# A change to a kernel

A Trainium2 kernel in raw Bass. Each change is traced through the code before it is run; then its result is given, and at the end why.

## The inputs

From the reference program:

~~~python
kernel_name = 'mk_adaln_d1_jaxref_r8_4c14a4'
~~~

The reference program's inputs, by name, type and shape:

~~~text
L0_attn_x: float32 [8, 256, 128]
L0_attn_w_down_q: float32 [64, 128]
L0_attn_w_down_kv: float32 [64, 128]
L0_attn_w_up_q: float32 [1024, 64]
L0_attn_w_up_k: float32 [1024, 64]
L0_attn_w_up_v: float32 [1024, 64]
L0_attn_w_out: float32 [128, 1024]
L0_attn_ln_scale: float32 [128]
L0_attn_ln_bias: float32 [128]
L0_ffn_gate_w: float32 [64, 128]
L0_ffn_gate_bias: float32 [64]
L0_ffn_eg_w: float32 [64, 64, 128]
L0_ffn_eu_w: float32 [64, 64, 128]
L0_ffn_ed_w: float32 [64, 128, 64]
L0_ffn_sg_w: float32 [128, 128]
L0_ffn_su_w: float32 [128, 128]
L0_ffn_sd_w: float32 [128, 128]
L0_c: float32 [8, 128]
L0_wmod: float32 [128, 768]
~~~

## The kernel

This version passes the check below. Parts that the changes do not touch are left out, as marked.

~~~python
# ... lines 1 to 4 stand in the diff
F32 = mybir.dt.float32
F32R = mybir.dt.float32r
ALU = mybir.AluOpType
ACT = mybir.ActivationFunctionType
AX = mybir.AxisListType
ds = bass.ds
P = 128
B, SEQ, D = 8, 256, 128
T = B * SEQ
NT = T // P
CH = 512
NCH = T // CH
H, DH, DL = 16, 64, 64
NP = H // 2
E, INTER, K_EXP = 64, 64, 6
G, K_GRP = 8, 4
NPAIR = 1 + E // 2
WCOL = 512
WVAL = 384
LN_EPS = 1e-5
QK_SCALE = DH ** -0.5
TAKEN = -3e38
FILLER = -2e38
SWAP = [i ^ 1 for i in range(32)]
def bcast(ap, axis, n):
    return ap.unsqueeze(axis).to_broadcast([*ap.shape[:axis], n, *ap.shape[axis:]])
def wait(eng, sem, value):
    if isinstance(value, int) and value <= 0:
        return
    eng.wait_ge(sem, value)
def chunks(eng):
    yield 0
    with eng.Fori(1, NCH - 1) as c:
        yield c
# ... lines 39 to 45 stand in the diff
    for b in batches(eng):
        for j in range(NP):
            yield b * NP + j, b, j
def later(b, j, by):
    if j + by < 0:
        return None if isinstance(b, int) and b == 0 else (b - 1, j + by + NP)
# ... lines 52 to 57 stand in the diff
    with eng.Fori(1, (NPAIR - 1) // 2) as i:
        yield 2 * i, 0, i + 1
        yield 2 * i + 1, 1, i + 2
    yield NPAIR - 1, 0, None
# ... lines 62 to 68 stand in the diff
            return ctx.enter_context(nc.semaphore(name))
        x_sb = sb("x_sb", [P, NT, D])
        mod = sb("mod", [P, B, 6, D])
        ident = sb("ident", [P, P])
        gate_w = sb("gate_w", [P, E])
        gate_b = sb("gate_b", [P, E])
# ... lines 75 to 110 stand in the diff
            row_sum = [asb(f"row_sum{i}", [P, 4]) for i in range(2)]
# ... lines 112 to 142 stand in the diff
            h_hi = [msb(f"h_hi{i}", [P, CH], F32R) for i in range(4)]
            h_lo = [msb(f"h_lo{i}", [P, CH], F32R) for i in range(4)]
            y_t = [msb(f"y_t{i}", [P, CH]) for i in range(2)]
            y = [msb(f"y{i}", [P, 4, D]) for i in range(2)]
        ps = ctx.enter_context(nc.psum_tensor("ps", [P, 8, CH], F32))
        up_ps = [ps[:, i, :] for i in range(2)]
        s_ps = ps[:, 2:4, :].rearrange("p h (c k) -> p (h c) k", c=2)
# ... lines 150 to 155 stand in the diff
        in_names = ("x", "c_t", "w_mod", "w_down", "w_up", "wv_diag", "wo_t", "ln_col", "rope",
                    "ident", "gate_w", "gate_b")
        in_x = [sem(f"in_x{c}") for c in range(NCH)]
        in_s = {n: sem("in_" + n) for n in in_names[1:]}
        in_w = [sem("in_w_even"), sem("in_w_odd")]
        (c_silu, c_spread, mod_mm, mod_copied, mod_one, w_up_split_hi, w_up_split,
         wvo_mm, wvo_ready) = map(sem, (
# ... lines 163 to 168 left out
        up_mm, scaled_ready, swap_ready, sin_done, qk_ready, s_mm, max_ready, neg_ready, exp_done, \
            inv_ready, probs0_ready, probs1_ready, t_mm, t0_copied, t1_copied, kv_ready, pv_mm, mix_ready, fin_mm, \
            fin_copied, gated, x2_ready = map(sem, (
# ... lines 172 to 174 left out
        rs_a, rs_b, rs_c = ([sem(f"var_{k}"), sem(f"rstd_{k}")] for k in "abc")
        half_ready, sign_ready, size_ready, gate_ready = map(sem, (
            "half_ready", "sign_ready", "size_ready", "gate_ready"))
# ... lines 178 to 190 stand in the diff
                "silu_ready", "hu_ready", "he_ready", "hhi_ready", "hlo_ready", "down_mm"))
        yt_ready, y_mm, y_gated, y_ready, stored = map(sem, (
# ... lines 193 to 195 left out
        def _(sp):
            sp.dma_start(c_t[:, :], io["c_t"]).then_inc(in_s["c_t"], 16)
# ... lines 198 to 201 left out
            for name, tile in (("ident", ident), ("ln_col", ln_col), ("w_down", w_down), ("w_up", w_up),
                               ("rope", rope), ("wv_diag", wv_diag), ("wo_t", wo_t),
                               ("gate_w", gate_w)):
# ... lines 205 to 217 left out
        def _(pe):
            pe.wait_ge(c_spread, 1)
            pe.wait_ge(in_s["w_mod"], 16)
            for b in range(B):
                mm = pe.matmul(ps[:, b // 2, (b % 2) * 2 * D:(b % 2 + 1) * 2 * D], c_rep[:, b, :],
# ... lines 223 to 266 left out
            def score(n, b, j):
                pe.wait_ge(qk_ready, n + 1)
                for h in range(2):
                    wait(pe, exp_done, 4 * n - 2 + 2 * h)
                    r = slice(DH * h, DH * (h + 1))
                    for qh in range(2):
                        mm = pe.matmul(s_ps[:, 2 * h + qh, :], qk[j % 4][r, qh * P:(qh + 1) * P],
                                       qk[j % 4][r, SEQ:2 * SEQ], start=True, stop=True)
                    mm.then_inc(s_mm, 1)
            def turn(n, b, j):
                for h in range(2):
                    pe.wait_ge((probs0_ready, probs1_ready)[h], 2 * n + 2 if h == 0 else n + 1)
                    wait(pe, (t0_copied, t1_copied)[h], n)
                    for kh in range(2):
                        for qh in range(2):
                            at = kh * SEQ + qh * P
                            mm = pe.transpose(t_ps[h][:, at:at + P],
                                              probs[j % 2][:, 2 * h + qh, kh * P:(kh + 1) * P], ident[:, :])
                    mm.then_inc(t_mm, 1)
            def mix(n, b, j):
# ... lines 287 to 290 left out
                for kh in range(2):
                    for h in range(2):
                        mm = pe.matmul(o_ps[DL * h:DL * (h + 1), 0:SEQ], kv_now[:, kh, :],
                                       probs_t[j % 2][:, h, kh * SEQ:(kh + 1) * SEQ],
                                       start=(kh == 0), stop=(kh == 1))
                mm.then_inc(pv_mm, 1)
            def finish(n, b, j):
                pe.wait_ge(mix_ready, n + 1)
                if j == 0:
                    wait(pe, fin_copied, b)
                for qh in range(2):
                    mm = pe.matmul(f_ps[:, qh * D:(qh + 1) * D], mix_t[j % 2][:, qh * P:(qh + 1) * P],
# ... lines 303 to 333 stand in the diff
                                   start=(k == 0), stop=(k == 2))
                return mm
            def down(u, c, par, first, last):
                pe.wait_ge(hlo_ready, u + 1)
                wcols = slice(256, 384)
                for a, x, k in ((w_hi, h_hi, 0), (w_hi, h_lo, 1), (w_lo, h_hi, 2)):
# ... lines 340 to 374 stand in the diff
            for c in range(NCH):
                pe.wait_ge(yt_ready, c + 1)
                for k in range(4):
                    mm = pe.transpose(ps[:, c, k * P:(k + 1) * P], y_t[c % 2][:, k * P:(k + 1) * P],
                                      ident[:, :])
# ... lines 380 to 400 stand in the diff
            dve.tensor_copy(c_rep[:, :, :], c_t[:, :].unsqueeze(2).to_broadcast([P, B, P])
                            ).then_inc(c_spread, 1)
            dve.wait_ge(mod_copied, B // 2)
            dve.tensor_scalar(mod[:, :, 1, :], mod[:, :, 1, :], 1.0, None, ALU.add).then_inc(mod_one, 1)
            for c in range(NCH):
                dve.wait_ge(in_x[c], 16)
            dve.wait_ge(mod_one, 1)
# ... lines 408 to 446 left out
            for i, a in enumerate((2, 5)):
# ... lines 448 to 451 left out
                dve.scalar_tensor_tensor(gate_size[:, :, :], gate, 4.0, gate_sign[:, :, :], ALU.mult,
                                         ALU.mult).then_inc(size_ready, 1)
                dve.wait_ge(size_ready, i + 1)
# ... lines 455 to 460 stand in the diff
                wait(dve, qk_ready, n - 1)
                dve.tensor_tensor(scaled[j % 2][:, :].rearrange("p (a t) -> p a t", a=2),
                                  up_ps[j % 2].rearrange("p (a t) -> p a t", a=2),
                                  bcast(rope[:, 0, :], 1, 2), ALU.mult).then_inc(scaled_ready, 1)
# ... lines 465 to 474 left out
            def invert(n, b, j):
# ... lines 476 to 478 left out
                for i in range(2):
                    dve.tensor_scalar(probs[j % 2][:, i, :], probs[j % 2][:, i, :],
                                      inv_sum[j % 2][:, i:i + 1], None, ALU.mult).then_inc(probs0_ready, 1)
            def copy_t0(n, b, j):
                dve.wait_ge(t_mm, 2 * n + 1)
                wait(dve, pv_mm, n - 1)
                dve.tensor_copy(probs_t[j % 2][:, 0, :], t_ps[0]).then_inc(t0_copied, 1)
            def output(b):
                dve.wait_ge(fin_mm, NP * b + NP)
# ... lines 488 to 578 stand in the diff
            for p, par, loads in pairs(dve):
                for c in range(NCH):
                    u = p * NCH + c
                    if c == 2 and loads is not None:
                        wait(dve, down_mm, NCH * p)
                        round_weights(1 - par, 16 * loads)
                    dve.wait_ge(upx_mm, u + 1)
# ... lines 586 to 601 stand in the diff
                dve.tensor_tensor(y[c % 2][:, :, :].rearrange("p (b t) d -> p b t d", t=2),
                                  ps[:, c, :].rearrange("p (b t d) -> p b t d", t=2, d=D),
# ... lines 604 to 606 left out
                dve.tensor_tensor(y[c % 2][:, :, :], y[c % 2][:, :, :], x_sb[:, 4 * c:4 * c + 4, :],
                                  ALU.add).then_inc(y_ready, 1)
        @block.scalar
        def _(act):
# ... lines 611 to 623 left out
            for c in chunks(act):
                act.wait_ge(hT_mm, c + 1)
                wait(act, lat_mm, c)
                act.activation(hT[:, :], ps[:, 0, :], ACT.Identity, bias=ln_col[:, 1:2],
                               scale=ln_col[:, 0:1]).then_inc(hT_ready, 1)
# ... lines 629 to 642 left out
            def copy_t1(n, b, j):
                act.wait_ge(t_mm, 2 * n + 2)
                wait(act, pv_mm, n - 1)
                act.copy(probs_t[j % 2][:, 1, :], t_ps[1]).then_inc(t1_copied, 1)
            def copy_mix(n, b, j):
# ... lines 648 to 667 stand in the diff
                act.activation(silu_g[c][:, :], ring(u, c, 0), ACT.Silu).then_inc(silu_ready, 1)
            def split_high(u, c):
                act.wait_ge(he_ready, u + 1)
                wait(act, down_mm, u - 3)
                act.copy(h_hi[c][:, :], h_e[c][:, :]).then_inc(hhi_ready, 1)
# ... lines 673 to 685 stand in the diff
                wait(act, y_mm, c - 1)
                act.copy(y_t[c % 2][:, :], acc[c]).then_inc(yt_ready, 1)
# ... lines 688 to 702 stand in the diff
                inverse_root(rs_b, 4, c)
            pool.wait_ge(in_s["rope"], 16)
            def rotate(n, b, j):
                pool.wait_ge(swap_ready, n + 1)
                sw = swapped[j % 2][:, :].rearrange("p (a t) -> p a t", a=2)
                pool.tensor_tensor(sw, sw, bcast(rope[:, 1, :], 1, 2), ALU.mult).then_inc(sin_done, 1)
# ... lines 709 to 713 left out
            def normalise(n, b, j):
                pool.wait_ge(inv_ready, n + 1)
                pool.tensor_tensor(probs[j % 2][:, 2:4, :], probs[j % 2][:, 2:4, :],
                                   inv_sum[j % 2][:, 2:4].unsqueeze(2).to_broadcast([P, 2, SEQ]), ALU.mult
                                   ).then_inc(probs1_ready, 1)
            def latents_now(n, b, j):
                if j == 0:
                    wait(pool, pv_mm, n)
                    copy(kv_now[:, :, :].rearrange("p a d -> p (a d)"),
                         ckv_tok[:, ds(b * 2, 2), :].rearrange("p a d -> p (a d)")).then_inc(kv_ready, 1)
            def residual(b):
                pool.wait_ge(gate_ready, 1)
                pool.wait_ge(fin_copied, b + 1)
                pool.tensor_tensor(att_y[:, :, :], att_y[:, :, :],
                                   mod[:, ds(b, 1), 2, :].to_broadcast([P, 2, D]), ALU.mult
                                   ).then_inc(gated, 1)
# ... lines 730 to 735 stand in the diff
            for n, b, j in steps(pool):
                for stage, by in ((rotate, 3), (latents_now, 0), (normalise, 1)):
# ... lines 738 to 771 stand in the diff
def rope_tables():
    inv = 1.0 / 10000.0 ** (np.arange(0, DH, 2, dtype=np.float32) / DH)
# ... lines 774 to 810 left out
        at = slice(WVAL + INTER * (e % 2), WVAL + INTER * (e % 2 + 1))
# ... lines 812 to 825 left out
~~~

## The check

Each version is built for the chip and then run in the instruction-level simulator with its race detector on. The run must end, and the outputs must be finite and agree with the reference within bounds. A version can fail by a data race, a semaphore race, a deadlock, NaN or inf, wrong values, a read of memory that it has not written, or a refusal by the build. The simulator fills memory that was never written with NaN and refuses most reads of bytes that still belong to an earlier tile.

## Change 1, to the kernel above

~~~diff
--- before.py
+++ after.py
@@ -1,4 +1,5 @@
 from contextlib import ExitStack
+from itertools import count
 import numpy as np
 import concourse.bass as bass
 from concourse import mybir
@@ -39,7 +40,8 @@
     yield NCH - 1
 def batches(eng):
     yield 0
-    with eng.Fori(1, B - 1) as b:
+    yield 1
+    with eng.Fori(2, B - 1) as b:
         yield b
     yield B - 1
 def steps(eng):
@@ -52,6 +54,8 @@
     if j + by >= NP:
         return None if isinstance(b, int) and b == B - 1 else (b + 1, j + by - NP)
     return b, j + by
+def behind(b, by):
+    return not isinstance(b, int) or b >= by
 def pairs(eng):
     yield 0, 0, 1
     yield 1, 1, 2
@@ -62,7 +66,7 @@
 def adaln_kernel(nc, io, out):
     ctx = ExitStack()
     with ctx:
-        attn_mem, moe_mem = ExitStack(), ExitStack()
+        attn_mem, ahead_mem, moe_mem = ExitStack(), ExitStack(), ExitStack()
         def sb(name, shape, dt=F32, where=ctx):
             return where.enter_context(nc.sbuf_tensor(name, shape, dt))
         def sem(name):
@@ -75,36 +79,58 @@
         w_raw = [sb(f"w_raw{i}", [P, WCOL]) for i in range(2)]
         w_hi = [sb(f"w_hi{i}", [P, WCOL], F32R) for i in range(2)]
         w_lo = [sb(f"w_lo{i}", [P, WCOL], F32R) for i in range(2)]
-        stats = sb("stats", [P, 8, 6])
-        mv = sb("mv", [P, 8, 2])
-        var_eps = sb("var_eps", [P, 8])
-        rstd = sb("rstd", [P, 8])
-        unused = sb("unused", [P, 1])
+        ones = sb("ones", [P, CH], F32R)
+        stats = sb("stats", [P, 10, 6])
+        mv = sb("mv", [P, 10, 2])
+        var_eps = sb("var_eps", [P, 10])
+        rstd = sb("rstd", [P, 10])
+        unused = sb("unused", [P, P])
+        unused_pool = sb("unused_pool", [P, 1])
         one = sb("one", [P, 1])
-        minus_half = sb("minus_half", [P, 8])
+        minus_half = sb("minus_half", [P, 4])
+        h2_hi = sb("h2_hi", [P, T], F32R)
+        h2_lo = sb("h2_lo", [P, T], F32R)
+        comb_s = sb("comb_s", [P, T], F32R)
+        h2_now = sb("h2_now", [P, 2, D])
+        h2t_now = sb("h2t_now", [P, SEQ])
+        scores = sb("scores", [P, 2, E + 8])
+        chosen = sb("chosen", [P, 2, E + 8])
+        grp = sb("grp", [P, 2, 2 * G])
+        grp_chosen = sb("grp_chosen", [P, 2, 2 * G])
+        grp_top = sb("grp_top", [P, 2, 8])
+        grp_mask = sb("grp_mask", [P, 2, G])
+        exp_top = sb("exp_top", [P, 2, 8])
+        comb = sb("comb", [P, 2, E])
+        comb_sum = sb("comb_sum", [P, 2])
+        comb_inv = sb("comb_inv", [P, 2])
+        comb_2 = sb("comb_2", [P, 2, 2 * E])
+        combt_now = sb("combt_now", [P, SEQ])
         with attn_mem:
-            def asb(name, shape, dt=F32):
-                return sb(name, shape, dt, attn_mem)
-            h0 = asb("h0", [P, NT, D])
+            def asb(name, shape, dt=F32, where=attn_mem):
+                return sb(name, shape, dt, where)
             cq = asb("cq", [P, T], F32R)
             ckv = asb("ckv", [P, T], F32R)
             ckv_tok = asb("ckv_tok", [P, NT, DL])
+            w_up_hi = asb("w_up_hi", [P, 2, H * DH], F32R)
+            w_up_lo = asb("w_up_lo", [P, 2, H * DH], F32R)
+            w_vo = asb("w_vo", [P, NP, D])
+            h0 = asb("h0", [P, NT, D])
             hT = asb("hT", [P, CH])
             hn = asb("hn", [P, 4, D])
-            w_down = asb("w_down", [P, 2, 2 * DL])
-            w_up = asb("w_up", [P, 2, H * DH])
-            w_up_hi = asb("w_up_hi", [P, 2, H * DH], F32R)
-            w_up_lo = asb("w_up_lo", [P, 2, H * DH], F32R)
-            wv_diag = asb("wv_diag", [P, NP, P])
-            wo_t = asb("wo_t", [P, NP, D])
-            w_vo = asb("w_vo", [P, NP, D])
-            ln_col = asb("ln_col", [P, 2])
-            c_t = asb("c_t", [P, B])
-            c_rep = asb("c_rep", [P, B, P])
-            w_mod = asb("w_mod", [P, 6 * D])
             rope = asb("rope", [P, 2, SEQ])
+            with ahead_mem:
+                w_down = asb("w_down", [P, 2, 2 * DL], where=ahead_mem)
+                w_up = asb("w_up", [P, 2, H * DH], where=ahead_mem)
+                wv_diag = asb("wv_diag", [P, NP, P], where=ahead_mem)
+                wo_t = asb("wo_t", [P, NP, D], where=ahead_mem)
+                ln_col = asb("ln_col", [P, 2], where=ahead_mem)
+                c_t = asb("c_t", [P, B], where=ahead_mem)
+                c_rep = asb("c_rep", [P, B, P], where=ahead_mem)
+                w_mod = asb("w_mod", [P, 6 * D], where=ahead_mem)
+                gate_sign = asb("gate_sign", [P, B, D], where=ahead_mem)
+                gate_size = asb("gate_size", [P, B, D], where=ahead_mem)
+            scaled = [asb(f"scaled{i}", [P, CH]) for i in range(2)]
             swapped = [asb(f"swapped{i}", [P, CH]) for i in range(2)]
-            scaled = [asb(f"scaled{i}", [P, CH]) for i in range(2)]
             qk = [asb(f"qk{i}", [P, CH]) for i in range(4)]
             row_max = [asb(f"row_max{i}", [P, 4]) for i in range(2)]
             neg_max = [asb(f"neg_max{i}", [P, 4]) for i in range(2)]
@@ -112,31 +138,12 @@
             inv_sum = [asb(f"inv_sum{i}", [P, 4]) for i in range(2)]
             probs = [asb(f"probs{i}", [P, 4, SEQ]) for i in range(2)]
             probs_t = [asb(f"probs_t{i}", [P, 2, CH]) for i in range(2)]
-            gate_sign = asb("gate_sign", [P, B, D])
-            gate_size = asb("gate_size", [P, B, D])
             kv_now = asb("kv_now", [P, 2, DL])
             mix_t = [asb(f"mix_t{i}", [P, SEQ]) for i in range(2)]
             att_y = asb("att_y", [P, 2, D])
         with moe_mem:
             def msb(name, shape, dt=F32):
                 return sb(name, shape, dt, moe_mem)
-            h2 = msb("h2", [P, NT, D])
-            h2_t = msb("h2_t", [P, T])
-            h2_hi = msb("h2_hi", [P, T], F32R)
-            h2_lo = msb("h2_lo", [P, T], F32R)
-            comb_s = msb("comb_s", [P, T], F32R)
-            ones = msb("ones", [P, CH], F32R)
-            scores = msb("scores", [P, NT, E + 8])
-            chosen = msb("chosen", [P, NT, E + 8])
-            grp = msb("grp", [P, NT, 2 * G])
-            grp_chosen = msb("grp_chosen", [P, NT, 2 * G])
-            grp_top = msb("grp_top", [P, NT, 8])
-            grp_mask = msb("grp_mask", [P, NT, G])
-            exp_top = msb("exp_top", [P, NT, 8])
-            comb = msb("comb", [P, NT, E])
-            comb_sum = msb("comb_sum", [P, NT])
-            comb_inv = msb("comb_inv", [P, NT])
-            comb_2 = msb("comb_2", [P, NT, 2 * E])
             silu_g = [msb(f"silu_g{i}", [P, CH]) for i in range(4)]
             h_u = [msb(f"h_u{i}", [P, CH]) for i in range(4)]
             h_e = [msb(f"h_e{i}", [P, CH]) for i in range(4)]
@@ -150,6 +157,7 @@
         t_ps = [ps[:, 4 + i, :] for i in range(2)]
         o_ps = ps[:, 6, :]
         f_ps = ps[:, 7, 0:2 * D]
+        side_ps = ps[:, 6, SEQ:2 * SEQ]
         acc = [ps[:, 4 + i, :] for i in range(4)]
         def ring(u, c, r):
             return ps[:, (3 * c + r) % 4, :]
@@ -178,13 +186,13 @@
         st_c, ag_c, nm_c, ml_c, h2_ready, h2t_mm, h2t_ready, h2hi_ready, h2lo_ready = map(sem, (
             "st_c", "ag_c", "nm_c", "ml_c", "h2_ready", "h2t_mm", "h2t_ready", "h2hi_ready",
             "h2lo_ready"))
-        filler_ready, logit_mm, sig_ready, sc_ready, gm_ready, gtop, gtop_set, gpick, gmask_ready, \
-            masked_ready, etop, etop_set, epick, comb_ready, csum_ready, ceps, cinv, comb2_ready, \
-            combt_mm, comb_hi, combs_ready, ones_ready = map(sem, (
-                "filler_ready", "logit_mm", "sig_ready", "sc_ready", "gm_ready", "gtop", "gtop_set",
-                "gpick", "gmask_ready", "masked_ready", "etop", "etop_set", "epick", "comb_ready",
-                "csum_ready", "ceps", "cinv", "comb2_ready", "combt_mm", "comb_hi", "combs_ready",
-                "ones_ready"))
+        filler_ready, logit_mm, exp_ready, plus_ready, sig_ready, sc_ready, gm_ready, gtop, gtop_set, \
+            gpick, gmask_ready, masked_ready, etop, etop_set, epick, comb_ready, csum_ready, ceps, \
+            cinv, comb2_ready, combt_mm, combt_ready, comb_hi, combs_ready, ones_ready = map(sem, (
+                "filler_ready", "logit_mm", "exp_ready", "plus_ready", "sig_ready", "sc_ready",
+                "gm_ready", "gtop", "gtop_set", "gpick", "gmask_ready", "masked_ready", "etop",
+                "etop_set", "epick", "comb_ready", "csum_ready", "ceps", "cinv", "comb2_ready",
+                "combt_mm", "combt_ready", "comb_hi", "combs_ready", "ones_ready"))
         w_rounded, w_split, gate_mm, upx_mm, sel_mm, silu_ready, hu_ready, he_ready, \
             hhi_ready, hlo_ready, down_mm = map(sem, (
                 "w_rounded", "w_split", "gate_mm", "upx_mm", "sel_mm",
@@ -303,31 +311,50 @@
                                    w_vo[:, j, :], start=(j == 0 and qh == 0), stop=(j == NP - 1),
                                    skip_group_check=True)
                 mm.then_inc(fin_mm, 1)
+            def h2_turn(b):
+                pe.wait_ge(h2_ready, b + 1)
+                for k in range(2):
+                    mm = pe.transpose(side_ps[:, k * P:(k + 1) * P], h2_now[:, k, :], ident[:, :])
+                mm.then_inc(h2t_mm, 1)
+            def route(b):
+                pe.wait_ge(h2t_ready, b + 1)
+                for k in range(2):
+                    mm = pe.matmul(side_ps[:, k * E:(k + 1) * E], h2t_now[:, k * P:(k + 1) * P],
+                                   gate_w[:, :], start=True, stop=True)
+                mm.then_inc(logit_mm, 1)
+            def comb_turn(b, to):
+                pe.wait_ge(comb2_ready, b + 1)
+                for k in range(2):
+                    mm = pe.transpose(to[:, k * P:(k + 1) * P], comb_2[:, k, :], ident[:, :])
+                mm.then_inc(combt_mm, 1)
             for n in range(3):
                 project(n, 0, n)
             score(0, 0, 0)
+            pe.wait_ge(in_s["gate_w"], 16)
             for n, b, j in steps(pe):
+                side = None
+                if j == 0 and behind(b, 2):
+                    pe.wait_ge(mix_ready, n - 1)
+                    route(b - 2)
+                    side = (exp_ready, b - 1)
+                elif j == 6 and behind(b, 2):
+                    pe.wait_ge(mix_ready, n - 1)
+                    comb_turn(b - 2, side_ps)
+                    side = (combt_ready, b - 1)
+                elif j == 7 and behind(b, 1):
+                    pe.wait_ge(mix_ready, n - 1)
+                    h2_turn(b - 1)
+                    side = (h2t_ready, b)
                 for stage, by in ((score, 1), (mix, -1), (finish, -2), (project, 3), (turn, 0)):
                     at = later(b, j, by)
+                    if stage is mix and side:
+                        pe.wait_ge(*side)
                     if at:
                         stage(n + by, *at)
             mix(B * NP - 1, B - 1, NP - 1)
             finish(B * NP - 2, B - 1, NP - 2)
             finish(B * NP - 1, B - 1, NP - 1)
-            pe.wait_ge(fin_copied, B)
-            for c in range(NCH):
-                pe.wait_ge(h2_ready, c + 1)
-                for k in range(4):
-                    mm = pe.transpose(ps[:, c, k * P:(k + 1) * P], h2[:, 4 * c + k, :], ident[:, :])
-                mm.then_inc(h2t_mm, 1)
-            pe.wait_ge(in_s["gate_w"], 16)
-            for c in range(NCH):
-                pe.wait_ge(h2t_ready, c + 1)
-                for k in range(4):
-                    t = 4 * c + k
-                    mm = pe.matmul(ps[:, 4 + t // 8, (t % 8) * E:(t % 8 + 1) * E],
-                                   h2_t[:, t * P:(t + 1) * P], gate_w[:, :], start=True, stop=True)
-            mm.then_inc(logit_mm, 1)
+            route(B - 2)
             def product(bank, w, par, cols, c, first=True, last=True):
                 for a, x, k in ((w_hi, h2_hi, 0), (w_hi, h2_lo, 1), (w_lo, h2_hi, 2)):
                     mm = pe.matmul(bank, a[par][:, cols], x[:, c * CH:(c + 1) * CH],
@@ -340,35 +367,43 @@
                     mm = pe.matmul(acc[c], a[par][:, wcols], x[c][:, :], start=(first and k == 0),
                                    stop=(last and k == 2), skip_group_check=True)
                 mm.then_inc(down_mm, 1)
-            pe.wait_ge(h2lo_ready, NCH)
-            pe.wait_ge(sig_ready, 1)
-            pe.wait_ge(ones_ready, 1)
+            pe.wait_ge(ones_ready, 2)
             for p, par, _ in pairs(pe):
                 shared = isinstance(p, int) and p == 0
                 pe.wait_ge(w_split, p + 1)
                 for c in range(NCH):
                     u = p * NCH + c
                     wait(pe, he_ready, u - 1)
+                    if shared:
+                        pe.wait_ge(h2lo_ready, 2 * c + 2)
                     product(ring(u, c, 0), None, par, slice(0, 128), c).then_inc(gate_mm, 1)
+                    if shared and c == 2:
+                        pe.wait_ge(exp_ready, B - 1)
+                        h2_turn(B - 1)
+                    if shared and c == 3:
+                        route(B - 1)
                     wait(pe, silu_ready, u)
                     product(ring(u, c, 1), None, par, slice(128, 256), c).then_inc(upx_mm, 1)
                     wait(pe, hu_ready, u)
+                    if isinstance(p, int) and p == 1:
+                        pe.wait_ge(combs_ready, 2 * c + 2)
                     right = ones[:, :] if shared else comb_s[:, c * CH:(c + 1) * CH]
                     pe.matmul(ring(u, c, 2), w_hi[par][:, 384:512], right, start=True,
                               stop=True).then_inc(sel_mm, 1)
                     if shared and c < 2:
                         continue
+                    if isinstance(p, int) and p == 1 and c < 2:
+                        if c == 1:
+                            pe.wait_ge(combt_ready, B - 1)
+                        comb_turn(B - 2 + c, ps[:, 7, c * SEQ:(c + 1) * SEQ])
+                        if c == 0:
+                            pe.wait_ge(exp_ready, B)
+                        else:
+                            pe.wait_ge(combt_ready, B)
+                    if shared and c == 2:
+                        pe.wait_ge(t1_copied, B * NP)
                     down(u - 2, (c - 2) % 4, par if c >= 2 else 1 - par,
                          isinstance(p, int) and u - 2 < NCH, False)
-                if shared:
-                    pe.wait_ge(comb2_ready, 1)
-                    pe.wait_ge(he_ready, NCH)
-                    for k in range(NCH):
-                        for i in range(4):
-                            mm = pe.transpose(ps[:, k, i * P:(i + 1) * P], comb_2[:, 4 * k + i, :],
-                                              ident[:, :])
-                        mm.then_inc(combt_mm, 1)
-                    pe.wait_ge(combs_ready, NCH)
             U = NPAIR * NCH
             down(U - 2, 2, 0, False, True)
             down(U - 1, 3, 0, False, True)
@@ -380,21 +415,23 @@
                 mm.then_inc(y_mm, 1)
         @block.vector
         def _(dve):
+            word = count()
             def wait_by_memset(sem, value):
                 dve.wait_ge(sem, value)
-                dve.memset(unused[:, :], 0.0)
-            def layernorm_stats(src, k0, st, ag, rs, done):
-                for k in range(4):
+                at = next(word) % P
+                dve.memset(unused[:, at:at + 1], 0.0)
+            def layernorm_stats(src, k0, st, ag, rs, done, tiles=4):
+                for k in range(tiles):
                     dve.bn_stats(stats[:, k0 + k, :], src(k)).then_inc(st, 1)
-                wait_by_memset(st, 4 * done + 4)
-                for k in range(4):
+                wait_by_memset(st, tiles * done + tiles)
+                for k in range(tiles):
                     dve.bn_aggr(mv[:, k0 + k, :], stats[:, k0 + k, :]).then_inc(ag, 1)
-                dve.wait_ge(ag, 4 * done + 4)
-                dve.tensor_scalar(var_eps[:, k0:k0 + 4], mv[:, k0:k0 + 4, 1], LN_EPS, None, ALU.add
-                                  ).then_inc(rs[0], 1)
-            def normalise(dst, src, k0, rs, done, ready):
+                dve.wait_ge(ag, tiles * done + tiles)
+                dve.tensor_scalar(var_eps[:, k0:k0 + tiles], mv[:, k0:k0 + tiles, 1], LN_EPS, None,
+                                  ALU.add).then_inc(rs[0], 1)
+            def normalise(dst, src, k0, rs, done, ready, tiles=4):
                 dve.wait_ge(rs[1], done + 1)
-                for k in range(4):
+                for k in range(tiles):
                     dve.tensor_scalar(dst(k), src(k), mv[:, k0 + k, 0:1], rstd[:, k0 + k:k0 + k + 1],
                                       ALU.subtract, ALU.mult).then_inc(ready, 1)
             dve.wait_ge(c_silu, 1)
@@ -455,6 +492,8 @@
                 dve.scalar_tensor_tensor(gate, gate_size[:, :, :], 0.5, gate_sign[:, :, :], ALU.max,
                                          ALU.mult).then_inc(gate_ready, 1)
                 dve.wait_ge(gate_ready, i + 1)
+            dve.wait_ge(in_w[0], 16)
+            dve.tensor_copy(w_hi[0][:, :], w_raw[0][:, :]).then_inc(w_rounded, 1)
             dve.wait_ge(in_s["rope"], 16)
             def rotate(n, b, j):
                 dve.wait_ge(up_mm, n + 1)
@@ -488,91 +527,98 @@
                 dve.wait_ge(x2_ready, b + 1)
                 dve.tensor_tensor(att_y[:, :, :], f_ps.rearrange("p (t d) -> p t d", t=2),
                                   h0[:, ds(b * 2, 2), :], ALU.add).then_inc(fin_copied, 1)
+            def h2_stats(b):
+                wait_by_memset(x2_ready, b + 2)
+                layernorm_stats(lambda k: x_sb[:, ds(2 * b + k, 1), :], 8, st_c, ag_c, rs_c, b, 2)
+            def h2_scale(b):
+                wait(dve, h2t_mm, b)
+                normalise(lambda k: h2_now[:, k:k + 1, :], lambda k: x_sb[:, ds(2 * b + k, 1), :],
+                          8, rs_c, b, nm_c, 2)
+                dve.wait_ge(nm_c, 2 * b + 2)
+                dve.tensor_tensor(h2_now[:, :, :], h2_now[:, :, :],
+                                  mod[:, ds(b, 1), 4, :].to_broadcast([P, 2, D]), ALU.mult
+                                  ).then_inc(ml_c, 1)
+                dve.wait_ge(ml_c, b + 1)
+                dve.tensor_tensor(h2_now[:, :, :], h2_now[:, :, :],
+                                  mod[:, ds(b, 1), 3, :].to_broadcast([P, 2, D]), ALU.add
+                                  ).then_inc(h2_ready, 1)
+            sc = scores[:, :, 0:E]
+            by_group = sc.rearrange("p t (g e) -> p t g e", g=G)
+            def group_scores(b):
+                dve.wait_ge(exp_ready, b + 1)
+                dve.tensor_scalar(sc, sc, 1.0, None, ALU.add).then_inc(plus_ready, 1)
+                dve.wait_ge(plus_ready, b + 1)
+                dve.reciprocal(sc, sc).then_inc(sig_ready, 1)
+                dve.wait_ge(sig_ready, b + 1)
+                dve.tensor_tensor(sc, sc, bcast(gate_b[:, :], 1, 2), ALU.add).then_inc(sc_ready, 1)
+                dve.wait_ge(sc_ready, b + 1)
+                dve.tensor_reduce(grp[:, :, 0:G], by_group, AX.X, ALU.max).then_inc(gm_ready, 1)
+            def take(picked, top, of, n, keep, found, cleared, taken, b):
+                for k in range(2):
+                    dve.max(top[:, k, :], of[:, k, 0:n]).then_inc(found, 1)
+                dve.wait_ge(found, 2 * b + 2)
+                dve.memset(top[:, :, keep:8], FILLER).then_inc(cleared, 1)
+                wait_by_memset(cleared, b + 1)
+                for k in range(2):
+                    dve.match_replace(picked[:, k, :], top[:, k, :], of[:, k, :], TAKEN
+                                      ).then_inc(taken, 1)
+            def choose_groups(b):
+                wait_by_memset(gm_ready, b + 1)
+                take(grp_chosen, grp_top, grp, G, K_GRP, gtop, gtop_set, gpick, b)
+            def mask_groups(b):
+                dve.wait_ge(gpick, 2 * b + 2)
+                dve.tensor_scalar(grp_mask[:, :, :], grp_chosen[:, :, 0:G], TAKEN, None, ALU.is_equal
+                                  ).then_inc(gmask_ready, 1)
+                dve.wait_ge(gmask_ready, b + 1)
+                dve.tensor_tensor(by_group, by_group,
+                                  grp_mask[:, :, :].unsqueeze(3).to_broadcast([P, 2, G, E // G]),
+                                  ALU.mult).then_inc(masked_ready, 1)
+            def choose_experts(b):
+                wait_by_memset(masked_ready, b + 1)
+                take(chosen, exp_top, scores, E, K_EXP, etop, etop_set, epick, b)
+            def expert_weights(b):
+                dve.wait_ge(epick, 2 * b + 2)
+                dve.scalar_tensor_tensor(comb[:, :, :], chosen[:, :, 0:E], TAKEN, sc, ALU.is_equal,
+                                         ALU.mult).then_inc(comb_ready, 1)
+                dve.wait_ge(comb_ready, b + 1)
+                dve.tensor_reduce(comb_sum[:, :], comb[:, :, :], AX.X, ALU.add).then_inc(csum_ready, 1)
+                dve.wait_ge(csum_ready, b + 1)
+                dve.tensor_scalar(comb_sum[:, :], comb_sum[:, :], 1e-8, None, ALU.add).then_inc(ceps, 1)
+                dve.wait_ge(ceps, b + 1)
+                dve.reciprocal(comb_inv[:, :], comb_sum[:, :]).then_inc(cinv, 1)
+                dve.wait_ge(cinv, b + 1)
+                wait(dve, combt_mm, b)
+                for half in range(2):
+                    ins = dve.tensor_tensor(comb_2[:, :, half * E:(half + 1) * E], comb[:, :, :],
+                                            comb_inv[:, :].unsqueeze(2).to_broadcast([P, 2, E]),
+                                            ALU.mult)
+                ins.then_inc(comb2_ready, 1)
+            def comb_low(b):
+                dve.wait_ge(comb_hi, b + 1)
+                cs = comb_s[E:P, ds(b * SEQ, SEQ)]
+                dve.tensor_tensor(cs, combt_now[E:P, :], cs, ALU.subtract).then_inc(combs_ready, 1)
             for n in range(3):
                 rotate(n, 0, n)
             maximum(0, 0, 0)
             invert(0, 0, 0)
+            dve.wait_ge(in_s["gate_b"], 16)
+            dve.wait_ge(filler_ready, 3)
             for n, b, j in steps(dve):
                 for stage, by in ((copy_t0, -1), (maximum, 1), (rotate, 3), (invert, 1)):
                     at = later(b, j, by)
                     if at:
                         stage(n + by, *at)
-                if j == 1 and not (isinstance(b, int) and b == 0):
-                    output(b - 1)
+                for stage, when, by in ((comb_low, 7, 2), (group_scores, 0, 2), (output, 1, 1),
+                                        (choose_groups, 1, 2), (mask_groups, 2, 2), (h2_stats, 3, 1),
+                                        (choose_experts, 4, 2), (h2_scale, 5, 1),
+                                        (expert_weights, 5, 2)):
+                    if j == when and behind(b, by):
+                        stage(b - by)
             copy_t0(B * NP - 1, B - 1, NP - 1)
             output(B - 1)
-            dve.wait_ge(x2_ready, B + 1)
-            dve.wait_ge(mod_one, 2)
-            def stats_c(c):
-                layernorm_stats(lambda k: x_sb[:, 4 * c + k, :], 4 * (c % 2), st_c, ag_c, rs_c, c)
-            for c in range(NCH):
-                if c == 0:
-                    stats_c(0)
-                if c + 1 < NCH:
-                    stats_c(c + 1)
-                normalise(lambda k: h2[:, 4 * c + k, :], lambda k: x_sb[:, 4 * c + k, :],
-                          4 * (c % 2), rs_c, c, nm_c)
-                dve.wait_ge(nm_c, 4 * c + 4)
-                h2c = h2[:, 4 * c:4 * c + 4, :].rearrange("p (b t) d -> p b t d", t=2)
-                dve.tensor_tensor(h2c, h2c, bcast(mod[:, 2 * c:2 * c + 2, 4, :], 2, 2), ALU.mult
-                                  ).then_inc(ml_c, 1)
-                dve.wait_ge(ml_c, c + 1)
-                dve.tensor_tensor(h2c, h2c, bcast(mod[:, 2 * c:2 * c + 2, 3, :], 2, 2), ALU.add
-                                  ).then_inc(h2_ready, 1)
-            for c in range(NCH):
-                dve.wait_ge(h2t_ready, c + 1)
-                dve.tensor_copy(h2_hi[:, c * CH:(c + 1) * CH], h2_t[:, c * CH:(c + 1) * CH]
-                                ).then_inc(h2hi_ready, 1)
-            dve.wait_ge(in_w[0], 16)
-            dve.tensor_copy(w_hi[0][:, :], w_raw[0][:, :]).then_inc(w_rounded, 1)
-            dve.wait_ge(filler_ready, 3)
-            dve.wait_ge(sig_ready, 1)
-            dve.wait_ge(in_s["gate_b"], 16)
-            sc = scores[:, :, 0:E]
-            dve.tensor_tensor(sc, sc, bcast(gate_b[:, :], 1, NT), ALU.add).then_inc(sc_ready, 1)
-            dve.wait_ge(sc_ready, 1)
-            dve.tensor_reduce(grp[:, :, 0:G], sc.rearrange("p t (g e) -> p t g e", g=G), AX.X, ALU.max
-                              ).then_inc(gm_ready, 1)
-            dve.wait_ge(gm_ready, 1)
-            for t in range(NT):
-                dve.max(grp_top[:, t, :], grp[:, t, 0:G]).then_inc(gtop, 1)
-            dve.wait_ge(gtop, NT)
-            dve.memset(grp_top[:, :, K_GRP:8], FILLER).then_inc(gtop_set, 1)
-            dve.wait_ge(gtop_set, 1)
-            for t in range(NT):
-                dve.match_replace(grp_chosen[:, t, :], grp_top[:, t, :], grp[:, t, :], TAKEN
-                                  ).then_inc(gpick, 1)
-            dve.wait_ge(gpick, NT)
-            dve.tensor_scalar(grp_mask[:, :, :], grp_chosen[:, :, 0:G], TAKEN, None, ALU.is_equal
-                              ).then_inc(gmask_ready, 1)
-            dve.wait_ge(gmask_ready, 1)
-            dve.tensor_tensor(sc.rearrange("p t (g e) -> p t g e", g=G),
-                              sc.rearrange("p t (g e) -> p t g e", g=G),
-                              grp_mask[:, :, :].unsqueeze(3).to_broadcast([P, NT, G, E // G]), ALU.mult
-                              ).then_inc(masked_ready, 1)
-            dve.wait_ge(masked_ready, 1)
-            for t in range(NT):
-                dve.max(exp_top[:, t, :], scores[:, t, 0:E]).then_inc(etop, 1)
-            dve.wait_ge(etop, NT)
-            dve.memset(exp_top[:, :, K_EXP:8], FILLER).then_inc(etop_set, 1)
-            dve.wait_ge(etop_set, 1)
-            for t in range(NT):
-                dve.match_replace(chosen[:, t, :], exp_top[:, t, :], scores[:, t, :], TAKEN
-                                  ).then_inc(epick, 1)
-            dve.wait_ge(epick, NT)
-            dve.scalar_tensor_tensor(comb[:, :, :], chosen[:, :, 0:E], TAKEN, sc, ALU.is_equal, ALU.mult
-                                     ).then_inc(comb_ready, 1)
-            dve.wait_ge(comb_ready, 1)
-            dve.tensor_reduce(comb_sum[:, :], comb[:, :, :], AX.X, ALU.add).then_inc(csum_ready, 1)
-            dve.wait_ge(csum_ready, 1)
-            dve.tensor_scalar(comb_sum[:, :], comb_sum[:, :], 1e-8, None, ALU.add).then_inc(ceps, 1)
-            dve.wait_ge(ceps, 1)
-            dve.reciprocal(comb_inv[:, :], comb_sum[:, :]).then_inc(cinv, 1)
-            dve.wait_ge(cinv, 1)
-            for half in range(2):
-                ins = dve.tensor_tensor(comb_2[:, :, half * E:(half + 1) * E], comb[:, :, :],
-                                        comb_inv[:, :].unsqueeze(2).to_broadcast([P, NT, E]), ALU.mult)
-            ins.then_inc(comb2_ready, 1)
+            group_scores(B - 2)
+            choose_groups(B - 2)
+            h2_stats(B - 1)
             def round_weights(par, value):
                 dve.wait_ge(in_w[par], value)
                 dve.tensor_copy(w_hi[par][:, :], w_raw[par][:, :]).then_inc(w_rounded, 1)
@@ -586,16 +632,21 @@
                     dve.wait_ge(silu_ready, u + 1)
                     dve.tensor_tensor(h_u[c][:, :], ring(u, c, 1), silu_g[c][:, :], ALU.mult
                                       ).then_inc(hu_ready, 1)
+                    for stage, when, b in ((group_scores, 4, 7), (choose_experts, 5, 7),
+                                           (comb_low, 6, 7)):
+                        if isinstance(u, int) and u == when:
+                            stage(b)
                     dve.wait_ge(sel_mm, u + 1)
                     dve.wait_ge(hu_ready, u + 1)
                     wait(dve, hlo_ready, u - 3)
                     dve.tensor_tensor(h_e[c][:, :], ring(u, c, 2), h_u[c][:, :], ALU.mult
                                       ).then_inc(he_ready, 1)
-                if isinstance(p, int) and p == 0:
-                    for k in range(NCH):
-                        dve.wait_ge(comb_hi, k + 1)
-                        cs = comb_s[E:P, k * CH:(k + 1) * CH]
-                        dve.tensor_tensor(cs, ps[E:P, k, :], cs, ALU.subtract).then_inc(combs_ready, 1)
+                    for stage, when, b in ((h2_scale, 0, 7), (mask_groups, 1, 6),
+                                           (choose_experts, 2, 6), (expert_weights, 3, 6),
+                                           (choose_groups, 4, 7), (mask_groups, 4, 7),
+                                           (expert_weights, 5, 7), (comb_low, 5, 6)):
+                        if isinstance(u, int) and u == when:
+                            stage(b)
             for c in range(NCH):
                 dve.wait_ge(y_mm, c + 1)
                 wait(dve, stored, 16 * (c - 1))
@@ -648,20 +699,45 @@
                 act.wait_ge(pv_mm, n + 1)
                 wait(act, fin_mm, n - 1)
                 act.copy(mix_t[j % 2][:, :], o_ps[:, 0:SEQ]).then_inc(mix_ready, 1)
+            def copy_h2t(b):
+                act.wait_ge(h2t_mm, b + 1)
+                wait(act, logit_mm, b)
+                wait(act, h2lo_ready, b)
+                act.copy(h2t_now[:, :], side_ps).then_inc(h2t_ready, 1)
+            def h2_high(b):
+                act.wait_ge(h2t_ready, b + 1)
+                act.copy(h2_hi[:, ds(b * SEQ, SEQ)], h2t_now[:, :]).then_inc(h2hi_ready, 1)
+            def logit_exp(b):
+                act.wait_ge(logit_mm, b + 1)
+                wait(act, comb2_ready, b)
+                act.activation(scores[:, :, 0:E], side_ps[:, 0:2 * E].rearrange("p (t e) -> p t e", e=E),
+                               ACT.Exp, scale=-1.0).then_inc(exp_ready, 1)
+            def copy_combt(b, of):
+                act.wait_ge(combt_mm, b + 1)
+                wait(act, combs_ready, b)
+                act.copy(combt_now[:, :], of).then_inc(combt_ready, 1)
+            def comb_high(b):
+                act.wait_ge(combt_ready, b + 1)
+                act.copy(comb_s[:, ds(b * SEQ, SEQ)], combt_now[:, :]).then_inc(comb_hi, 1)
             exponent(0, 0, 0)
             for n, b, j in steps(act):
+                if j == 0 and behind(b, 2):
+                    logit_exp(b - 2)
+                elif j == 6 and behind(b, 2):
+                    copy_combt(b - 2, side_ps)
+                elif j == 7 and behind(b, 1):
+                    copy_h2t(b - 1)
                 for stage, by in ((copy_t1, -1), (exponent, 1), (copy_mix, -1)):
                     at = later(b, j, by)
                     if at:
                         stage(n + by, *at)
+                if j == 6 and behind(b, 2):
+                    comb_high(b - 2)
+                elif j == 7 and behind(b, 1):
+                    h2_high(b - 1)
             copy_t1(B * NP - 1, B - 1, NP - 1)
             copy_mix(B * NP - 1, B - 1, NP - 1)
-            for c in range(NCH):
-                act.wait_ge(h2t_mm, c + 1)
-                act.copy(h2_t[:, c * CH:(c + 1) * CH], ps[:, c, :]).then_inc(h2t_ready, 1)
-            act.wait_ge(logit_mm, 1)
-            act.activation(scores[:, :, 0:E], ps[:, 4:6, :].rearrange("p a (t e) -> p (a t) e", e=E),
-                           ACT.Sigmoid).then_inc(sig_ready, 1)
+            logit_exp(B - 2)
             def silu(u, c):
                 act.wait_ge(gate_mm, u + 1)
                 wait(act, hu_ready, u - 3)
@@ -673,13 +749,19 @@
             for p, par, _ in pairs(act):
                 first = isinstance(p, int) and p == 0
                 for c in range(NCH):
-                    silu(p * NCH + c, c)
+                    u = p * NCH + c
+                    silu(u, c)
+                    if isinstance(u, int) and u == 2:
+                        copy_h2t(B - 1)
+                        h2_high(B - 1)
+                    if isinstance(u, int) and u == 3:
+                        logit_exp(B - 1)
+                    if isinstance(u, int) and u == 5:
+                        for k in range(2):
+                            copy_combt(B - 2 + k, ps[:, 7, k * SEQ:(k + 1) * SEQ])
+                            comb_high(B - 2 + k)
                     if not (first and c == 0):
-                        split_high(p * NCH + c - 1, (c - 1) % 4)
-                if first:
-                    for k in range(NCH):
-                        act.wait_ge(combt_mm, k + 1)
-                        act.copy(comb_s[:, k * CH:(k + 1) * CH], ps[:, k, :]).then_inc(comb_hi, 1)
+                        split_high(u - 1, (c - 1) % 4)
             split_high(NPAIR * NCH - 1, 3)
             for c in range(NCH):
                 act.wait_ge(down_mm, (NPAIR - 1) * NCH + c + 1)
@@ -688,15 +770,21 @@
         @block.gpsimd
         def _(pool):
             pool.memset(minus_half[:, :], -0.5).then_inc(half_ready, 1)
-            pool.memset(att_y[:, :, :], 0.0).then_inc(x2_ready, 1)
+            pool.memset(unused_pool[:, :], 0.0).then_inc(x2_ready, 1)
+            pool.memset(scores[:, :, E:E + 8], FILLER).then_inc(filler_ready, 1)
+            pool.memset(grp[:, :, G:2 * G], FILLER).then_inc(filler_ready, 1)
+            pool.memset(combt_now[:, :], 1.0).then_inc(filler_ready, 1)
+            pool.wait_ge(filler_ready, 3)
+            for k in range(2):
+                pool.tensor_copy(ones[:, k * SEQ:(k + 1) * SEQ], combt_now[:, :]).then_inc(ones_ready, 1)
             pool.memset(one[:, :], 1.0).then_inc(half_ready, 1)
             pool.wait_ge(half_ready, 2)
             def copy(to, of):
                 return pool.tensor_tensor(to, of, one[:, 0:1].to_broadcast([P, of.shape[1]]), ALU.mult)
-            def inverse_root(rs, k0, done):
+            def inverse_root(rs, k0, done, tiles=4):
                 pool.wait_ge(rs[0], done + 1)
-                at = slice(k0, k0 + 4)
-                pool.tensor_tensor(rstd[:, at], var_eps[:, at], minus_half[:, at], ALU.pow
+                at = slice(k0, k0 + tiles)
+                pool.tensor_tensor(rstd[:, at], var_eps[:, at], minus_half[:, 0:tiles], ALU.pow
                                    ).then_inc(rs[1], 1)
             for c in chunks(pool):
                 inverse_root(rs_a, 0, c)
@@ -730,6 +818,16 @@
                 pool.wait_ge(gated, b + 1)
                 pool.tensor_tensor(x_sb[:, ds(b * 2, 2), :], att_y[:, :, :], x_sb[:, ds(b * 2, 2), :],
                                    ALU.add).then_inc(x2_ready, 1)
+            def h2_low(b):
+                pool.wait_ge(h2hi_ready, b + 1)
+                cols = ds(b * SEQ, SEQ)
+                pool.tensor_tensor(h2_lo[:, cols], h2t_now[:, :], h2_hi[:, cols], ALU.subtract
+                                   ).then_inc(h2lo_ready, 1)
+            def weights_low(p, par):
+                pool.wait_ge(w_rounded, p + 1)
+                pool.tensor_tensor(w_lo[par][:, 0:WVAL], w_raw[par][:, 0:WVAL], w_hi[par][:, 0:WVAL],
+                                   ALU.subtract).then_inc(w_split, 1)
+            weights_low(0, 0)
             for n in range(3):
                 rotate(n, 0, n)
             normalise(0, 0, 0)
@@ -738,34 +836,24 @@
                     at = later(b, j, by)
                     if at:
                         stage(n + by, *at)
-                if j == 2 and not (isinstance(b, int) and b == 0):
+                if j == 2 and behind(b, 1):
                     residual(b - 1)
+                if j == 4 and behind(b, 1):
+                    inverse_root(rs_c, 8, b - 1, 2)
+                if j == 0 and behind(b, 2):
+                    h2_low(b - 2)
             residual(B - 1)
-            for c in range(NCH):
-                inverse_root(rs_c, 4 * (c % 2), c)
-            pool.wait_ge(fin_mm, B * NP)
-            pool.memset(scores[:, :, E:E + 8], FILLER).then_inc(filler_ready, 1)
-            pool.memset(grp[:, :, G:2 * G], FILLER).then_inc(filler_ready, 1)
-            pool.memset(h_u[0][:, :], 1.0).then_inc(filler_ready, 1)
-            pool.wait_ge(filler_ready, 3)
-            pool.tensor_copy(ones[:, :], h_u[0][:, :]).then_inc(ones_ready, 1)
-            def weights_low(p, par):
-                pool.wait_ge(w_rounded, p + 1)
-                pool.tensor_tensor(w_lo[par][:, 0:WVAL], w_raw[par][:, 0:WVAL], w_hi[par][:, 0:WVAL],
-                                   ALU.subtract).then_inc(w_split, 1)
-            for c in range(NCH):
-                pool.wait_ge(h2hi_ready, c + 1)
-                cols = slice(c * CH, (c + 1) * CH)
-                pool.tensor_tensor(h2_lo[:, cols], h2_t[:, cols], h2_hi[:, cols], ALU.subtract
-                                   ).then_inc(h2lo_ready, 1)
+            h2_low(B - 2)
+            inverse_root(rs_c, 8, B - 1, 2)
             def split_low(u, c):
                 pool.wait_ge(hhi_ready, u + 1)
                 wait(pool, down_mm, u - 3)
                 pool.tensor_tensor(h_lo[c][:, :], h_e[c][:, :], h_hi[c][:, :], ALU.subtract
                                    ).then_inc(hlo_ready, 1)
-            weights_low(0, 0)
             for p, par, loads in pairs(pool):
                 for c in range(NCH):
+                    if isinstance(p, int) and p == 0 and c == 2:
+                        h2_low(B - 1)
                     split_low(p * NCH + c, c)
                     if c == 1 and loads is not None:
                         weights_low(p + 1, 1 - par)
~~~

### Trace

1. Hunks in order.
 - `batches` peels b=1, so the Fori runs b=2..6. `behind` is new.
 - SBUF: `h2_hi/lo`, `comb_s`, `ones` and the router tiles become permanent, and the router tiles per batch. `ahead_mem` is closed before `scaled`, so the attention scratch reuses its bytes. `minus_half` shrinks to 4, and `stats/mv/var_eps/rstd` grow to 10.
 - PSUM: `side_ps` = bank 6, columns 256..511.
 - Semaphores: adds `exp_ready`, `plus_ready`, `combt_ready`.
 - PE: router stages at j=0, 6, 7, with those of batch 7 and `comb_turn(6)` inside MoE pairs 0 and 1.
 - DVE: router stages spread over j and u, `w_hi[0]` rounded early, the `mod_one` wait removed.
 - ACT: exp replaces sigmoid, plus the copies for h2 and comb.
 - Pool: fillers, `ones` and `weights_low(0,0)` early; `h2_low` and `inverse_root` per batch.

2. Space. The permanent additions come to about 33 KiB. The earlier permanent tiles are about 46 KiB, and attention peaks near 90 KiB (55296 plus about 36480 bytes). About 170 KiB is well under 208.

3. Does attention scratch overwrite live `ahead_mem` bytes? Offsets: `w_down` 0, `w_up` 1024, `wv_diag` 9216, `wo_t` 13312, `ln_col` 17408, `c_rep` 17472, `w_mod` 21568, `gate_sign` 24640, `gate_size` 28736.
 - `scaled`/`swapped` (0..8191) lie on `w_down`/`w_up`. DVE writes them after `dve.wait_ge(up_mm, n + 1)`, after projection consumed the split weights. The split wait itself is in left-out lines.
 - `qk` lies on the end of `w_up`, covered by the split as above, and on `wv_diag` and `wo_t`, read by earlier PE work; matmuls complete in program order.
 - `probs` and `probs_t` cover `c_rep`, `w_mod` and the gate tiles. Their writers follow `scaled_ready`, which DVE raises only after `dve.wait_ge(gate_ready, i + 1)`.
 - `att_y`'s initial memset would have landed on a reused region; it is now `unused_pool`, and `output` writes `att_y` before `residual` reads it.

4. MoE over attention: MoE is 49152 bytes, exactly `cq` through `h0`. `silu_g` lies on `cq` and `h_u` on `ckv`, gated by PE products after the last project. `h_e` lies on `ckv_tok` and half of `w_up_hi`, after `sel_mm`. `h_lo` covers `w_vo`, read by finish(63), earlier on PE. `y_t` and `y` lie on `h0`, last read by `output(7)` on DVE, far earlier. Ordered.

5. Bank 6: can `side_ps` collide with `o_ps`? At step n PE first runs `pe.wait_ge(mix_ready, n - 1)`; the last mix issued is n-2, so its copy has finished. Mix n-1 then runs `pe.wait_ge(*side)`. At b=2, j=0 this is `exp_ready` 1, from `logit_exp(0)`. At j=6 it is `combt_ready` 1; at j=7 with b=2, `h2t_ready` 2. Each is raised by the ACT read of the bank. At the end, finish(63) waits `mix_ready` 64 before `route(6)`. No PE write meets an ACT read.

6. Does the in-loop chain stop anywhere? For b=2:
 - DVE j=1 `output(1)` needs finish(15), issued at PE step 17. Pool j=2 gives `x2_ready` 3, and DVE j=3 waits for b-1+2=3.
 - `rs_c[0]` 2 feeds pool j=4; DVE j=5 scales; PE j=7 waits `h2_ready` 2. ACT j=7 needs `h2t_mm` 2, `logit_mm` 1 (j=0) and `h2lo_ready` 1 (pool j=0).
 - Batch 0: exp j=0, groups j=0..2, experts j=4, weights j=5, PE turn j=6, ACT copies j=6, `comb_low` j=7. Each consumer sits at or after its producer's step and no earlier step needs it. The middle trip b=4 shifts the counts by 2; b=7 is the same with integers.

7. Buffer reuse. `h2t_now` is rewritten after `logit_mm` b and `h2lo_ready` b, and pool raises the latter only after waiting `h2hi_ready`, the count on `h2_high`. `scores` is rewritten after `comb2_ready` b. `comb_2` waits `combt_mm`, `h2_now` waits `h2t_mm`, `combt_now` waits `combs_ready`. The pool reads of `combt_now` for `ones` precede later pool work on which ACT's first copy depends, and each Q7 core runs instructions in order, as the Trainium skill's GPSIMD page says. The two halves fill 512 columns of `ones`, with count 2.

8. MoE pair 0. u=0: DVE ends with `h2_scale(7)`, needing pool's eighth inverse root, which is issued before the pool's pair loop. u=2: PE gate(2), then `exp_ready` 7, then `h2_turn(7)` on `h2_ready` 8. ACT silu(2) needs only gate(2), then copies and splits high; pool `h2_low(7)` gives `h2lo_ready` 8, which PE requires at c=3 (2*3+2). `route(7)` follows gate(3). ACT `logit_exp(7)` after silu(3) needs `comb2_ready` 7, from DVE's u=3 tail; that tail needs silu(3) and sel(3), both already free to run. No cycle.

9. MoE pair 1. u=4: PE sel, `comb_turn(6)`, `exp_ready` 8, down(2) into bank 6. DVE `group_scores(7)` has `exp_ready` 8 from step 8. u=5: DVE `choose_experts(7)`, he(5), `expert_weights(7)`, `comb_low(6)`. PE issued sel(5) before waiting `comb2_ready` 8, so he(5) can run. ACT copies 6, then needs `combs_ready` 7 (that `comb_low(6)`), copies 7, and PE's `combt_ready` 8 opens bank 7 for down(3). u=6 needs `combs_ready` 6, already met; DVE's u=6 `comb_low(7)` gives 8 for u=7. It closes, first and last.

10. Banks 4, 5 and the ring at entry. down(0) waits `t1_copied` 64, and `hlo_ready` 1 implies DVE is past `copy_t0(63)`. Ring banks 0..3 previously had a `fin_copied` wait; turn(63) waited for probabilities derived from every score read, and score(63) needed `qk_ready` 64, which follows the `up_ps` reads. At u=4 the removed barrier is replaced by `he_ready` 3, which frees bank 0. Closed.

11. Removed `dve.wait_ge(mod_one, 2)`: is `mod` index 4 ready? The second increment is in a left-out line. Printed DVE line `.then_inc(mod_one, 1)` handles index 1. If the second is also in the DVE prologue, later DVE waits such as `gate_ready` 2 cover it, the queue being strict FIFO. It cannot be decided further from the printed lines.

12. Operands and early waits. `bn_stats` now takes `x_sb[:, ds(2 * b + k, 1), :]`, [P,1,128], one dimension more than before; nothing printed shows a refusal. `comb_low` has both SBUF inputs starting at partition 64, same quadrant. `match_replace` and `max` keep their per-row form and follow a memset that carries the wait. Fillers precede `filler_ready` 3. Pool touches no PSUM: `h2_low` reads `h2t_now`. The early `in_w[0]` wait depends on left-out SP lines.

13. Values. 1/(1+exp(-x)) is the sigmoid; per-batch masks, sums and the high/low split match the old arithmetic. Columns `ds(b * SEQ, SEQ)` tile T; chunk c uses batches 2c and 2c+1, matching waits 2c+2.

14. No fault is established. The riskiest access is the bank 7 staging at u=4..5, closed by `pe.wait_ge(combt_ready, B)` before down(3). The remaining doubt is the removed `mod_one` wait and the three-dimensional `bn_stats` source. The forecast is a pass.

Verdict before the run: it passes the check (chance of passing: 82 in 100).

### Result

The version passed the check.

## Why change 1 passed

A near version failed with a data race:

~~~text
PsumBankConflict: PSUM bank conflict (core 0): PE WRITE(ps) and the earlier Activation READ(ps) both use PSUM bank 7, partitions 0-31, and nothing orders them: the earlier instruction is Activation instruction #461 and engine PE is only synchronized with Activation instructions through #460.
Prior Instruction I-4098 : ACT TensorCopy wait:S[combs_ready]>=6 out=[dt.float32@combt_now_set:[[256, 128], [1, 256]]] in=[dt.float32@ps_set+3584:[[4096, 128], [1, 256]]]  update:S[combt_ready]++1
[cut]
~~~

From that version to this one:

~~~diff
--- before.py
+++ after.py
@@ -394,4 +394,6 @@
                         continue
                     if isinstance(p, int) and p == 1 and c < 2:
+                        if c == 1:
+                            pe.wait_ge(combt_ready, B - 1)
                         comb_turn(B - 2 + c, ps[:, 7, c * SEQ:(c + 1) * SEQ])
                         if c == 0:
@@ -632,5 +634,5 @@
                                       ).then_inc(hu_ready, 1)
                     for stage, when, b in ((group_scores, 4, 7), (choose_experts, 5, 7),
-                                           (comb_low, 6, 6), (comb_low, 6, 7)):
+                                           (comb_low, 6, 7)):
                         if isinstance(u, int) and u == when:
                             stage(b)
@@ -643,5 +645,5 @@
                                            (choose_experts, 2, 6), (expert_weights, 3, 6),
                                            (choose_groups, 4, 7), (mask_groups, 4, 7),
-                                           (expert_weights, 5, 7)):
+                                           (expert_weights, 5, 7), (comb_low, 5, 6)):
                         if isinstance(u, int) and u == when:
                             stage(b)
~~~

The easiest place to break is bank 7 in pair 1. PE transposes batch 6 into columns 0 to 255 at c=0 and batch 7 into columns 256 to 511 at c=1, while ACT copies the first half out in `copy_combt(B - 2 + k, ...)`. The PSUM page states that accesses by two engines to one bank and quadrant collide even at disjoint columns. `comb_turn(7)` itself waits only `comb2_ready` 8, and `expert_weights(7)` waits `combt_mm` 7, which says that PE wrote, not that ACT read. The added `pe.wait_ge(combt_ready, B - 1)`, value 7, orders the write after that copy.

The near version lacks it. Its message names ACT TensorCopy I-4098 with `combs_ready`>=6 and input `ps_set+3584`, 256 columns. 3584 is 7*512, so this is the batch 6 copy. The line of the PE write is cut, but the code leaves only `comb_turn(7)`: the next PE write to bank 7, `down(3)`, stands after `pe.wait_ge(combt_ready, B)`.

The `comb_low` move matters too. ACT's batch 7 copy waits `combs_ready` 7. With `comb_low(6)` at u=6, DVE would first wait `down_mm` 4 and then `upx_mm` 7, while PE stands at `pe.wait_ge(combt_ready, B)`: a likely deadlock. The near version has this order too, but its message reports only the race. At u=5, `(comb_low, 5, 6)` needs only PE work already issued.

On a chip. No chip run of this version is shown, and a pass in the simulator leaves that open.

The trace in hindsight. Step 9 decided the staging and rightly closed the `combs_ready` cycle, but it omits the `combt_ready` 7 wait, so the bank 7 conflict was not tested.
Step 14 is false for the staging: "closed by `pe.wait_ge(combt_ready, B)`". That wait does protect `down(3)`, but it stands after `comb_turn(7)`; the line protecting that write is `pe.wait_ge(combt_ready, B - 1)`.
Step 3 is false: "would have landed on a reused region". By its own offsets `ahead_mem` ends at 28736+4096=32832, while `att_y` begins at 35584.
Steps 3 and 11 rest partly on left-out lines (the weight split wait, the second `mod_one` increment). The pass settles for the checker the `mod` read and the `bn_stats` source shape.

To carry over. When two engines pass successive column halves of one PSUM bank, check that each later write is ordered after the reader's copy of the earlier half, as by a wait on the reader's semaphore, not only after the writer's own count. Then check that the reader's own waits can be met by work the writer has already issued.
